# A change to a kernel

A Trainium2 kernel in raw Bass for eight cores. Each change is traced through the code before it is run; then its result is given, and at the end why.

## The inputs

From the reference program:

~~~python
kernel_name = 'mk_xattn_ffn_d1_seqx_r2_94c7ef'
~~~

The reference program's inputs, by name, type and shape, before any split over the cores:

~~~text
x: float32 [16, 224, 512]
ctx_1024: float32 [16, 750, 512]
mask_BxS2_ik0: int32 [16, 750]
L0_xattn_Wq: float32 [512, 512]
L0_xattn_bq: float32 [512]
L0_xattn_Wk: float32 [512, 512]
L0_xattn_bk: float32 [512]
L0_xattn_Wv: float32 [512, 512]
L0_xattn_bv: float32 [512]
L0_xattn_Wo: float32 [512, 512]
L0_xattn_bo: float32 [512]
L0_ffn_w_gate: float32 [2048, 512]
L0_ffn_w_up: float32 [2048, 512]
L0_ffn_w_down: float32 [512, 2048]
~~~

## The kernel

This version passes the check below. Parts that the changes do not touch are left out, as marked.

~~~python
from contextlib import ExitStack, contextmanager
import concourse.bass as bass
from concourse import mybir
ALU = mybir.AluOpType
ACT = mybir.ActivationFunctionType
AX = mybir.AxisListType
F32 = mybir.dt.float32
F32R = mybir.dt.float32r
BF16 = mybir.dt.bfloat16
I16 = mybir.dt.int16
I32 = mybir.dt.int32
CORES = 8
P = 128
BATCH, SQ, SK, H = 16, 224, 750, 512
B = BATCH // CORES
NH, HD = 16, 32
INNER = 2048
# ... lines 18 to 24 stand in the diff
STARTS = [SK - WIN, SK - 2 * WIN, SK - 3 * WIN, 0]
OVERLAP = 4 * WIN - SK
# ... lines 27 to 31 left out
SCALE = HD ** -0.5
MASKED = -(2.0 ** 100)
# ... lines 34 to 39 stand in the diff
FFN_WEIGHTS = ("gate", "up", "down")
HALF = INNER // 2
# ... lines 42 to 47 stand in the diff
def cleared_semaphores(nc, tag):
    taken = []
    def sem(name):
        taken.append(nc.alloc_semaphore(name=tag + name))
        return taken[-1]
# ... lines 53 to 56 left out
class Ternary:
    def __init__(self, nc, c, d, ctx):
        sem = lambda n: ctx.enter_context(nc.semaphore("t_" + n))
# ... lines 60 to 64 left out
        self.done = [[sem(f"done{m}_{k}") for k in range(CHUNKS)] for m in range(3)]
    def raw(self, m, k):
        return self.c["raw"][m % 2][:, k * CF:(k + 1) * CF]
    def load(self, sp, m, k):
        if m == 2:
            sp.wait_ge(self.done[0][k], 1)
# ... lines 71 to 76 left out
    def total_of(self, m):
        return self.c["bank"][6][:, 480 + CHUNKS * m:480 + CHUNKS * (m + 1)]
    def total(self, pe, m):
        pe.wait_ge(self.summed, CHUNKS * (m + 1))
        self.nc.tensor.matmul(self.total_of(m), self.c["ones"][:], self.c["part"][:, m, :], start=True, stop=True,
                              skip_group_check=True).then_inc(self.totalled, 1)
    def mean(self, dve, m):
# ... lines 84 to 87 left out
        nc.vector.tensor_scalar(c["wmean"][:, m:m + 1], c["wsum"][:, m:m + 1], 1.0 / (INNER * H), 1e-5,
                                ALU.mult, ALU.max).then_inc(self.mean_chain, 1)
        dve.wait_ge(self.mean_chain, 2 * m + 2)
        nc.vector.reciprocal(c["winv"][:, m:m + 1], c["wmean"][:, m:m + 1]).then_inc(self.inverted, 1)
    def integers(self, act, m, k):
        act.wait_ge(self.inverted, m + 1)
        self.nc.scalar.activation(self.chunk(m, k).bitcast(I16), self.raw(m, k), ACT.Copy,
                                  scale=self.c["winv"][:, m:m + 1]).then_inc(self.scaled[k], 1)
    def signs(self, dve, m, k):
        dve.wait_ge(self.scaled[k], 1)
        t = self.chunk(m, k)
        self.nc.vector.tensor_scalar(t, t.bitcast(I16), -1.0, 1.0, ALU.max, ALU.min).then_inc(self.done[m][k], 1)
    def ternary(self, dve, m, k):
        t, nth = self.chunk(m, k), CHUNKS * m + k + 1
        dve.wait_ge(self.inverted, m + 1)
        self.nc.vector.tensor_scalar(t.bitcast(I16), self.raw(m, k), self.c["winv"][:, m:m + 1], 1.0,
                                     ALU.mult, ALU.min).then_inc(self.rounded, 1)
        dve.wait_ge(self.rounded, nth)
        self.nc.vector.tensor_scalar(t, t.bitcast(I16), -1.0, None, ALU.max).then_inc(self.done[m][k], 1)
    def ready(self, pe, m):
        for k in range(CHUNKS):
            pe.wait_ge(self.done[m][k], 1)
    def chunk(self, m, k):
        return self.flat(m)[:, k * CF:(k + 1) * CF]
# ... lines 112 to 147 stand in the diff
        self.xq_turned, self.xq_placed = sem("xq_turned"), sem("xq_placed")
        self.gu_ready, self.sl_ready, self.h_ready = sem("gu_ready"), sem("sl_ready"), sem("h_ready")
        self.chain_b, self.hq_ready, self.dq_ready = sem("chain_b"), sem("hq_ready"), sem("dq_ready")
        self.h_scaled = [sem(f"h_scaled{g}") for g in range(2)]
        self.h_rest_placed = sem("h_rest_placed")
        self.h_turned, self.h_placed, self.d_ready, self.y_ready = sem("h_turned"), sem("h_placed"), sem("d_ready"), sem("y_ready")
# ... lines 154 to 192 stand in the diff
            pe.wait_ge(self.xq_placed, t + 1)
        if t == 0 and n == 0:
# ... lines 195 to 274 stand in the diff
        self.nc.vector.drain()
        self.nc.vector.bn_aggr(self.mv[:], self.stats[:]).then_inc(self.chain_a, 1)
        dve.wait_ge(self.chain_a, self.CA * t + 1)
        self.nc.vector.tensor_scalar(self.veps[:], self.mv[:, 1:2], EPS, None, ALU.add).then_inc(self.veps_ready, 1)
    def scaled(self, dve, t):
        dve.wait_ge(self.rstd_ready, t + 1)
        self.nc.vector.tensor_scalar(self.xn, self.x1[t], self.mv[:, 0:1], self.rstd[:], ALU.subtract, ALU.mult).then_inc(self.chain_a, 1)
        dve.wait_ge(self.chain_a, self.CA * t + 2)
        self.nc.vector.tensor_reduce(self.amax[:], self.xn, AX.X, ALU.max, apply_absolute_value=True).then_inc(self.chain_a, 1)
    def quantised(self, dve, t):
        dve.wait_ge(self.tern.mean_chain, 4)
        dve.wait_ge(self.chain_a, self.CA * t + 3)
# ... lines 287 to 293 stand in the diff
        at_least(dve, self.xq_turned, t - 1)
        self.nc.vector.tensor_scalar(self.xq[t % 2].bitcast(I16), self.xn, self.qs[:, 1:2], 127.0, ALU.mult, ALU.min).then_inc(self.xq_scaled, 1)
        dve.wait_ge(self.xq_scaled, t + 1)
# ... lines 297 to 340 stand in the diff
            for t in range(TILES):
                self.biased(pool, t)
        if n == 4:
            self.power(pool, 0)
# ... lines 345 to 351 stand in the diff
        self.power(pool, 3)
# ... lines 353 to 360 left out
    def pe_main(self, pe):
        self.gate_up(pe, 0, 0)
        self.gate_up(pe, 0, 1)
        self.project(pe, 2)
        self.gate_up(pe, 0, 2)
        self.turn_x(pe, 1)
        self.gate_up(pe, 0, 3)
        for t in range(1, TILES):
            self.gate_up(pe, t, 0)
            if t == 1:
# ... lines 371 to 379 stand in the diff
        self.turn_h(pe, TILES - 1, 0)
        self.turn_h(pe, TILES - 1, 1)
        self.down_last(pe)
# ... lines 383 to 389 stand in the diff
        self.silu(act, 0, 1)
        tern.integers(act, 2, 0)
        self.silu(act, 0, 2)
        self.place_x(act, 1)
        tern.integers(act, 2, 1)
        self.silu(act, 0, 3)
        tern.integers(act, 2, 2)
# ... lines 397 to 410 stand in the diff
        self.place_first(act)
        self.place_h(act, TILES - 1, 1)
# ... lines 413 to 425 left out
    def dve_main(self, dve):
        for t in range(TILES):
# ... lines 428 to 434 stand in the diff
            self.largest(dve, t, 1)
            if t == 1:
                self.tern.signs(dve, 2, 3)
            if t in (1, 2):
# ... lines 439 to 453 stand in the diff
            if t == TILES - 1:
# ... lines 455 to 464 left out
class Attention:
    def __init__(self, nc, c, d, ctx):
        sem = lambda n: ctx.enter_context(nc.semaphore("a_" + n))
        self.nc, self.c, self.d = nc, c, d
        bank = c["bank"]
        self.pK, self.pX, self.pQ, self.pV = bank[0:4], bank[4:8], bank[4:8], bank[4:8]
# ... lines 471 to 479 left out
        self.stat_done, self.veps_ready, self.rstd_ready = sem("stat_done"), sem("veps_ready"), sem("rstd_ready")
# ... lines 481 to 503 left out
    def load_x(self, sp, b):
        c, d = self.c, self.d
        at = slice(2 * b * H, 2 * (b + 1) * H)
        sp.dma_start(c["x"][:, at], d["x"][:, at]).then_inc(self.x_loaded[b], 16)
    def load_mask(self, sp, w, loaded):
        sp.wait_ge(self.constant, 7)
        for b in range(B):
            sp.dma_start(self.c["mask_i"][0:P:HD, b, :], self.d["mask"][b:b + 1, STARTS[w]:STARTS[w] + WIN].to_broadcast([P // HD, WIN])).then_inc(loaded, 16)
    def next_loads(self, sp):
# ... lines 513 to 517 left out
        self.load_mask(sp, 0, self.mask_loaded)
# ... lines 519 to 525 stand in the diff
    def pool_constants(self, pool):
        nc, c = self.nc, self.c
        nc.gpsimd.memset(c["ident"][:], 0.0).then_inc(self.constant, 1)
        pool.wait_ge(self.constant, 1)
        nc.gpsimd.affine_select(out=c["ident"][:], in_=c["ident"][:], compare_op=ALU.not_equal, fill=1.0,
                                base=0, pattern=[[-1, P]], channel_multiplier=1).then_inc(self.constant, 1)
        nc.gpsimd.memset(c["half"][:], -0.5).then_inc(self.constant, 1)
# ... lines 533 to 535 left out
        nc.gpsimd.memset(c["mxs"][:], 0.0).then_inc(self.constant, 1)
# ... lines 537 to 543 stand in the diff
                                  accum_out=self.c["early"][:]).then_inc(self.counted, 1)
# ... lines 545 to 548 left out
    def norm(self, dve):
        nc, c = self.nc, self.c
        for j in range(TILES):
            dve.wait_ge(self.x_loaded[j // 2], 16)
            nc.vector.bn_stats(c["stats"][:, j, :], c["x"][:, j * H:(j + 1) * H])
        nc.vector.drain()
        for j in range(TILES):
            ins = nc.vector.bn_aggr(c["mv"][:, j, :], c["stats"][:, j, :])
        ins.then_inc(self.stat_done, 1)
        dve.wait_ge(self.stat_done, 1)
        nc.vector.tensor_scalar(c["veps"][:], c["mv"][:, :, 1], EPS, None, ALU.add).then_inc(self.veps_ready, 1)
        dve.wait_ge(self.constant, 7)
        nc.vector.tensor_copy(c["ident_bf"][:], c["ident"][:]).then_inc(self.ident_bf_done, 1)
# ... lines 562 to 564 left out
        nc.vector.tensor_reduce(c["pick1"][:], c["pick4"][:].rearrange("p (t q) -> p q t", t=PARTS), AX.X, ALU.add).then_inc(self.picked, 1)
# ... lines 566 to 569 left out
            nc.vector.tensor_scalar(c["xhat"][:, j * H:(j + 1) * H], c["x"][:, j * H:(j + 1) * H], c["mv"][:, j, 0:1], c["rstd"][:, j:j + 1],
                                    ALU.subtract, ALU.mult).then_inc(c["normed"], 1)
# ... lines 572 to 591 left out
    def largest(self, dve, i, b, g, mx):
        dve.wait_ge(self.s_ready, i + 1)
        out = mx[:, b, :, 4 * g:4 * g + 4].rearrange("q a j -> q j a")
        self.nc.vector.tensor_reduce(out, self.pS.rearrange("q j (a k) -> q j a k", a=2), AX.X, ALU.max, negate=True).then_inc(self.max_done, 1)
    def parts(self, dve, b, done):
        nc, c = self.nc, self.c
        at_least(dve, self.max_done, done)
        of = c["mx"][:, b].rearrange("q a (g j) -> q a j g", j=4)
        rest = c["mx_rest"][:, b].rearrange("q a (g j) -> q a j g", j=4)
        to = [c["mxs"][:, b].rearrange("q a (j r) -> q a j r", r=HD)[:, :, :, t * QUADS:(t + 1) * QUADS] for t in range(PARTS)]
        nc.vector.tensor_copy(to[0], of).then_inc(self.parted, 1)
        dve.wait_ge(self.parted, 4 * b + 1)
        nc.vector.tensor_tensor(rest, of, to[0], ALU.subtract).then_inc(self.parted, 1)
        nc.vector.tensor_tensor(to[1], of, to[0], ALU.subtract).then_inc(self.parted, 1)
# ... lines 606 to 610 left out
    def normalise(self, dve, n):
# ... lines 612 to 615 left out
        dve.wait_ge(self.inverted, n + 1)
# ... lines 617 to 623 stand in the diff
        for half in range(2):
            of = slice(half * KC // 2, (half + 1) * KC // 2)
            self.nc.scalar.activation(self.c["wq_parts"][0][:, of], self.c["wq"][:, of], ACT.Copy).then_inc(self.wq_high, 1)
    def wq_to_low(self, dve, half):
        dve.wait_ge(self.wq_high, half + 1)
        of = slice(half * KC // 2, (half + 1) * KC // 2)
        self.nc.vector.tensor_tensor(self.c["wq_parts"][1][:, of], self.c["wq"][:, of], self.c["wq_parts"][0][:, of].bitcast(F32),
                                     ALU.subtract).then_inc(self.wq_low, 1)
    def wv_to_high(self, act):
        act.wait_ge(self.wv_loaded, 16)
        self.nc.scalar.activation(self.c["wv_parts"][0], self.c["wv"], ACT.Copy).then_inc(self.wv_high, 1)
# ... lines 635 to 637 left out
    def ctx_to_high(self, act):
        act.wait_ge(self.k_ready, KC)
        self.nc.scalar.activation(self.c["ctx_parts"][0], self.c["ctxT"], ACT.Copy).then_inc(self.ctx_high, 1)
    def ctx_to_low(self, dve):
        dve.wait_ge(self.ctx_high, 1)
        dve.wait_ge(self.k_ready, KC)
# ... lines 644 to 651 stand in the diff
        act.wait_ge(self.bias_loaded, 16)
        self.nc.scalar.activation(self.c["qT"][:, m, :], self.pQ[m][:, 0:TOK], ACT.Identity,
                                  bias=self.c["bias"][:, m:m + 1]).then_inc(self.q_taken, 1)
    def exponentials(self, act, n, half):
# ... lines 656 to 658 left out
        at_least(act, self.o_ready, n - 1)
        self.nc.scalar.activation(self.c["p"][n % 2][:, half], self.pE[:, :, half * SQ:(half + 1) * SQ], ACT.Exp, scale=SCALE,
                                  bias=self.c["mcol"][:, B * b + half:B * b + half + 1]).then_inc(self.p_ready, 1)
    def turn(self, pe, j):
# ... lines 663 to 670 stand in the diff
            pe.wait_ge(self.wq_high, 2)
# ... lines 672 to 674 left out
        for i, (a, b) in enumerate(PRODUCTS):
            for k in range(KC):
                if m == 0 and a == 1 and k % 2 == 0:
                    pe.wait_ge(self.wq_low, k // 2 + 1)
                ins = self.nc.tensor.matmul(self.pQ[m][:, 0:TOK], self.c["wq_parts"][a][:, k, m * P:(m + 1) * P], self.c["xT_parts"][b][:, k, :],
                                            start=(i == 0 and k == 0), stop=(i == 2 and k == KC - 1))
        ins.then_inc(self.q_ready, 1)
    def pe_keys(self, pe, k):
        pe.wait_ge(self.ctx_loaded[k], 16)
        for m in range(KC):
            ins = self.nc.tensor.matmul(self.pK[m][:, 0:KEYS], self.c["wk"][:, k, m * P:(m + 1) * P], self.c["ctxT"][:, k, :],
                                        start=(k == 0), stop=(k == KC - 1))
            if k == KC - 1:
                ins.then_inc(self.k_ready, 1)
    def pe_values(self, pe, j, ks):
# ... lines 690 to 696 left out
        for k in ks:
            for i, (a, b) in enumerate(PRODUCTS):
                ins = self.nc.tensor.matmul(self.pV[j][0:CH, :], self.c["ctx_parts"][a][:, k, j * CH:(j + 1) * CH], self.c["wv_parts"][b][:, k, :],
# ... lines 700 to 702 left out
    def turn_mask(self, pe, written):
        pe.wait_ge(self.mask_ready, written)
        for j in range(2 * B):
            ins = self.nc.tensor.matmul(self.pM[:, j:j + 1], self.c["mbias"][0:1, j // 2, 0, (j % 2) * CH:(j % 2 + 1) * CH],
                                        self.c["ones_bf"][0:1, 0:1], start=True, stop=True, skip_group_check=True)
        ins.then_inc(self.col_ready, 1)
    def scores(self, pe, i, b, g):
# ... lines 710 to 718 left out
        for a in range(2):
            at = b * SQ + a * QT
            for j in range(4):
                ins = self.nc.tensor.matmul(self.pS[:, j, a * WIN:(a + 1) * WIN], c["qT"][rows_of(j), g, at:at + QT],
                                            c["kT"][rows_of(j), g, b * WIN:(b + 1) * WIN], start=False, stop=True, skip_group_check=True)
        ins.then_inc(self.s_ready, 1)
    def turn_maxima(self, pe, b):
# ... lines 726 to 729 left out
        for a in range(2):
            at = b * SQ + a * QT
            ins = self.nc.tensor.transpose(self.pN[:, at:at + QT], self.c["mxs"][:, b, a, :], self.c["ident_bf"][0:QT, 0:QT])
        ins.then_inc(self.nm_turned, 1)
    def turned_scores(self, pe, n):
# ... lines 735 to 740 left out
        for half in range(2):
            at = b * WIN + half * CH
# ... lines 743 to 745 left out
            for j in range(4):
                ins = self.nc.tensor.matmul(self.pE[:, j, half * SQ:(half + 1) * SQ], c["pick"][rows_of(j), g, :],
                                            c["nmT"][rows_of(j), b, :], start=False, stop=True, skip_group_check=True)
        ins.then_inc(self.e_ready, 1)
    def weigh(self, pe, n):
# ... lines 751 to 757 left out
        for half in range(2):
            for j in range(4):
                at = (4 * g + j) * HD
                self.nc.tensor.matmul(out[rows_of(j), 0:SQ], c["v"][:, 2 * b + half, at:at + HD], c["p"][n % 2][:, half, j, :],
                                      start=(half == 0), stop=(half == 1), skip_group_check=True)
        for half in range(2):
            for j in range(4):
                ins = self.nc.tensor.matmul(out[rows_of(j), SQ:2 * SQ], c["ones"][0:CH, 0:HD], c["p"][n % 2][:, half, j, :],
# ... lines 766 to 785 left out
    sem = lambda n: ctx.enter_context(nc.semaphore("f_" + n))
# ... lines 787 to 979 left out
                            nc.vector.tensor_tensor(c["oT"][:, g, b * SQ:(b + 1) * SQ], kept_o[:, 0:SQ], c["rs"][:, n % 2, :], ALU.mult)
# ... lines 981 to 1053 left out
def build(nc, d):
    c = {}
    with ExitStack() as ctx:
        def keep(name, shape, dtype):
            c[name] = ctx.enter_context(nc.sbuf_tensor(name + "_kept", shape, dtype))
            return c[name]
        def under(name, columns):
            with nc.sbuf_tensor(name + "_kept", [P, columns], F32R) as part:
                c[name] = part[:]
        sem = lambda n: ctx.enter_context(nc.semaphore("c_" + n))
# ... lines 1064 to 1070 left out
        keep("half", [P, TILES], F32)
        keep("bias", [P, 2 * KC], F32)
        keep("bo", [P, H], F32)
        keep("bv", [CH, H], F32)
        keep("mask_i", [P, B, WIN], I32)
        keep("mbias", [P, B, 2, WIN], BF16)
# ... lines 1077 to 1086 stand in the diff
        keep("mxs", [QT, B, 2, P], BF16)
        keep("nmT", [P, B, SQ], BF16)
        keep("rs", [P, 2, SQ], F32)
# ... lines 1090 to 1096 stand in the diff
        keep("v", [CH, 2 * B, H], F32)
# ... lines 1098 to 1102 left out
        c["down"] = c["shared"][:, 0:2 * KC * H].bitcast(BF16).rearrange("p (a n) -> p a n", a=IC)
# ... lines 1104 to 1110 stand in the diff
        keep("wv_or_o", [P, KC * H], F32)
        c["wv"] = c["wv_or_o"][:].rearrange("p (c n) -> p c n", c=KC)
        c["oT"] = c["wv_or_o"][:, 0:KC * TOK].rearrange("p (c t) -> p c t", c=KC)
        keep("raw0", [P, FREE], F32)
        under("q_high", KC * (H + TOK))
        keep("raw1", [P, FREE], F32)
        c["raw"] = [c["raw0"][:], c["raw1"][:]]
# ... lines 1118 to 1120 left out
        c["gate"] = keep("gate_bf", [P, KC, INNER], BF16)[:]
# ... lines 1122 to 1129 left out
        c["banks"] = ctx.enter_context(nc.psum_tensor("banks", [P, 8, 512], F32))
# ... lines 1131 to 1133 left out
        def tile(name, shape, dtype):
            return ctx.enter_context(nc.sbuf_tensor("m_" + name, shape, dtype))
# ... lines 1136 to 1154 left out
def kernel(**inputs):
# ... lines 1156 to 1158 left out
    a = {short: np.asarray(inputs[name]) for short, name in _NAMES.items()}
    def by_rows(w):
        return np.ascontiguousarray(w.reshape(-1, P, w.shape[1]).transpose(1, 0, 2).reshape(P, -1))
    shared = {"w" + n: by_rows(a["w" + n]) for n in "qvo"}
    shared.update({n: by_rows(a[n].T) for n in FFN_WEIGHTS})
    shared["bias"] = np.ascontiguousarray(np.concatenate([a["b" + n].reshape(KC, P).T for n in "qk"], axis=1))
    shared.update({n: np.ascontiguousarray(a[n].reshape(1, H)) for n in ("bv", "bo")})
    maps = []
    for core in range(CORES):
# ... lines 1168 to 1174 stand in the diff
    nc = bacc.Bacc("TRN2", target_bir_lowering=False, num_devices=CORES)
    d = {n[3:]: nc.dram_tensor(n, v.shape, mybir.dt.from_np(v.dtype), kind="ExternalInput").ap() for n, v in maps[0].items()}
    d["out"] = nc.dram_tensor("out_0", (TOK, H), F32, kind="ExternalOutput").ap()
    build(nc, d)
    r = run_bass_kernel_spmd(nc, maps, core_ids=list(range(CORES)))
    return np.concatenate([r.results[core]["out_0"].reshape(B, SQ, H) for core in range(CORES)], axis=0)
~~~

## The check

Each version is built for the chip and then run in the instruction-level simulator with its race detector on. The run must end, and the outputs must be finite and agree with the reference within bounds. A version can fail by a data race, a semaphore race, a deadlock, NaN or inf, wrong values, a read of memory that it has not written, or a refusal by the build. The simulator fills memory that was never written with NaN and refuses most reads of bytes that still belong to an earlier tile.

## Change 1, to the kernel above

~~~diff
--- before.py
+++ after.py
@@ -18,7 +18,8 @@
 KC, IC = H // P, INNER // P
 TOK = B * SQ
 QT = SQ // 2
-TILES = TOK // QT
+AT, ROWS = (0, 128, 192, 320), (128, 64, 128, 128)
+TILES, SMALL = len(AT), 1
 WIN = 192
 CH = WIN // 2
 KEYS = B * WIN
@@ -34,6 +35,7 @@
 MAGIC = 12582912.0
 EPS = 1e-5
 NBLK = INNER // 512
+BLOCKS, PIECES, RESULTS, SCALES = (4, 2, 4, 4), (2, 1, 2, 2), (1, 2, 1, 2), (8, 7, 8, 8)
 FREE = INNER * H // P
 CHUNKS = 4
 CF = FREE // CHUNKS
@@ -42,6 +44,8 @@
 def at_least(eng, sem, value):
     if value > 0:
         eng.wait_ge(sem, value)
+def total_of(counts, t):
+    return sum(counts[:t])
 def rows_of(j):
     return slice(j * HD, (j + 1) * HD)
 @contextmanager
@@ -112,36 +116,37 @@
     def flat(self, m):
         return self.c[FFN_WEIGHTS[m]].rearrange("p a n -> p (a n)")
 class Ffn:
-    CA, CB = 7, 8
+    CA = 7
     def __init__(self, nc, c, d, tern, ctx, tile):
         sem = lambda n: ctx.enter_context(nc.semaphore("m_" + n))
         self.nc, self.c, self.d, self.tern, self.att = nc, c, d, tern, None
-        room = c["raw"][1][0:QT]
+        room = c["raw"][1]
         take = lambda at, n: room[:, at:at + n]
         self.h = take(0, INNER)
         self.sl = [take(INNER + i * 512, 512) for i in range(2)]
         self.hq = [take(INNER + 1024 + i * INNER // 2, INNER // 2).bitcast(BF16) for i in range(2)]
         self.y = [take(2 * INNER + 1024 + i * H, H) for i in range(2)]
         at = 2 * INNER + 1024 + 2 * H
-        self.hi = take(at + IC * QT // 2, INNER // 2).bitcast(I16)
-        self.hqT = c["raw"][1][:, at:at + IC * QT // 2].bitcast(BF16).rearrange("p (k t) -> p k t", t=QT)
+        self.hi = take(at + IC * P // 2, INNER // 2).bitcast(I16)
+        self.hqT = take(at, IC * P // 2).bitcast(BF16).rearrange("p (k t) -> p k t", t=P)
         spare = c["late_x"]
-        self.xn = spare[0:QT, 0:H]
-        self.xq = [spare[0:QT, H + i * H // 2:H + (i + 1) * H // 2].bitcast(BF16) for i in range(2)]
-        self.xqT = [spare[:, 2 * H + i * KC * QT // 2:2 * H + (i + 1) * KC * QT // 2].bitcast(BF16)
+        self.xn = spare[:, 0:H]
+        self.xq = [spare[:, H + i * H // 2:H + (i + 1) * H // 2].bitcast(BF16) for i in range(2)]
+        self.xqT = [spare[:, 2 * H + i * KC * P // 2:2 * H + (i + 1) * KC * P // 2].bitcast(BF16)
                     .rearrange("p (c t) -> p c t", c=KC) for i in range(2)]
         self.x1 = [c["x"][:, t * H:(t + 1) * H] for t in range(TILES)]
-        self.unused = tile("unused", [QT, 1], F32)
-        self.stats, self.mv = tile("stats", [QT, 6], F32), tile("mv", [QT, 2], F32)
-        self.veps, self.rstd = tile("veps", [QT, 1], F32), tile("rstd", [QT, 1], F32)
-        self.amax, self.clip, self.qs = tile("amax", [QT, 1], F32), tile("clip", [QT, 1], F32), tile("qs", [QT, 2], F32)
-        self.gu, self.dq = ([tile(f"{n}{t}", [QT, k], F32) for t in range(TILES)] for n, k in (("gu", 2), ("dq", 1)))
-        self.hmax, self.hclip, self.hs = tile("hmax", [QT, NBLK + 1], F32), tile("hclip", [QT, 1], F32), tile("hs", [QT, 2], F32)
+        self.unused = tile("unused", [P, 1], F32)
+        self.stats, self.mv = tile("stats", [P, 6], F32), tile("mv", [P, 2], F32)
+        self.veps, self.rstd = tile("veps", [P, 1], F32), tile("rstd", [P, 1], F32)
+        self.amax, self.clip, self.qs = tile("amax", [P, 1], F32), tile("clip", [P, 1], F32), tile("qs", [P, 2], F32)
+        self.gu, self.dq = ([tile(f"{n}{t}", [P, k], F32) for t in range(TILES)] for n, k in (("gu", 2), ("dq", 1)))
+        self.hmax, self.hclip, self.hs = tile("hmax", [P, NBLK + 1], F32), tile("hclip", [P, 1], F32), tile("hs", [P, 2], F32)
         bank = c["bank"]
         self.pT, self.pX, self.pG, self.pU, self.pD = bank[6], bank[7], bank[0:2], bank[2:4], bank[5]
         self.pH, self.pH0, self.pH1 = (bank[i].bitcast(BF16).rearrange("p (k t) -> p k t", t=P) for i in (4, 6, 7))
-        self.turned_x = self.pT.bitcast(BF16)[:, 0:KC * QT].rearrange("p (c t) -> p c t", c=KC)
-        self.a_ready = sem("a_ready")
+        self.turned_x = self.pT.bitcast(BF16)[:, 0:KC * P].rearrange("p (c t) -> p c t", c=KC)
+        self.swapped = self.pT[:, 496:498]
+        self.a_ready, self.hmax_swapped = sem("a_ready"), sem("hmax_swapped")
         self.x_biased, self.x1_ready, self.chain_a = sem("x_biased"), sem("x1_ready"), sem("chain_a")
         self.veps_ready, self.rstd_ready = sem("veps_ready"), sem("rstd_ready")
         self.xq_scaled, self.xq_ready = sem("xq_scaled"), sem("xq_ready")
@@ -154,39 +159,49 @@
         self.y_stored = [sem(f"y_stored{i}") for i in range(2)]
     def store(self, sp):
         for t in range(TILES - 1):
-            sp.wait_ge(self.y_ready, t + 1)
-            sp.dma_start(self.d["out"][t * QT:(t + 1) * QT, :], self.y[t % 2]).then_inc(self.y_stored[t % 2], 16)
+            sp.wait_ge(self.y_ready, total_of(RESULTS, t + 1))
+            out = self.d["out"][AT[t]:AT[t] + ROWS[t], :]
+            if t != SMALL:
+                sp.dma_start(out, self.y[t % 2]).then_inc(self.y_stored[t % 2], 16)
+            else:
+                for g in range(2):
+                    sp.dma_start(out[:, g * H // 2:(g + 1) * H // 2], self.y[t % 2][64 * g:64 * g + 64, 0:H // 2]).then_inc(self.y_stored[t % 2], 16)
         self.store_last(sp, 0)
     def all_stored(self, sp):
         sp.wait_ge(self.y_stored[0], 16 * TILES // 2)
-        sp.wait_ge(self.y_stored[1], 16 * (TILES // 2 + 1))
+        sp.wait_ge(self.y_stored[1], 16 * TILES)
     def store_last(self, eng, g):
-        eng.wait_ge(self.y_ready, TILES + g)
+        eng.wait_ge(self.y_ready, total_of(RESULTS, TILES - 1) + g + 1)
         at = slice(g * H // 2, (g + 1) * H // 2)
-        eng.dma_start(self.d["out"][(TILES - 1) * QT:TILES * QT, at], self.y[(TILES - 1) % 2][:, at]).then_inc(self.y_stored[1], 16)
+        eng.dma_start(self.d["out"][AT[TILES - 1]:TOK, at], self.y[(TILES - 1) % 2][:, at]).then_inc(self.y_stored[1], 16)
     def biased(self, pool, t):
         pool.wait_ge(self.c["bo_loaded"], 16)
         pool.wait_ge(self.c["normed"], TILES)
-        self.nc.gpsimd.tensor_tensor(self.x1[t], self.x1[t], self.c["bo"][0:QT, :], ALU.add).then_inc(self.x_biased, 1)
+        self.nc.gpsimd.tensor_tensor(self.x1[t], self.x1[t], self.c["bo"][:], ALU.add).then_inc(self.x_biased, 1)
     def power(self, pool, t):
         pool.wait_ge(self.veps_ready, t + 1)
         pool.wait_ge(self.x_biased, TILES)
-        self.nc.gpsimd.tensor_tensor(self.rstd[:], self.veps[:], self.c["half"][0:QT, 0:1], ALU.pow).then_inc(self.rstd_ready, 1)
+        self.nc.gpsimd.tensor_tensor(self.rstd[:], self.veps[:], self.c["half"][:, 0:1], ALU.pow).then_inc(self.rstd_ready, 1)
     def project(self, pe, t):
         pe.wait_ge(self.c["wo_loaded"], 16)
         if self.att:
             pe.wait_ge(self.att["o_taken"], QUADS if t < 2 else UNITS)
         at_least(pe, self.x1_ready, t)
         for k in range(KC):
-            ins = self.nc.tensor.matmul(self.pX[0:QT, :], self.c["oT"][:, k, t * QT:(t + 1) * QT], self.c["wo"][:, k, :],
-                                        start=(k == 0), stop=(k == KC - 1))
+            if t != SMALL:
+                ins = self.nc.tensor.matmul(self.pX, self.c["oT"][:, k, AT[t]:AT[t] + P], self.c["wo"][:, k, :],
+                                            start=(k == 0), stop=(k == KC - 1))
+            else:
+                for g in range(2):
+                    ins = self.nc.tensor.matmul(self.pX[64 * g:64 * g + 64, :], self.c["oT"][:, k, AT[t]:AT[t] + 64], self.c["wo"][:, k, :],
+                                                start=(k == 0), stop=(k == KC - 1), skip_group_check=True)
         ins.then_inc(self.a_ready, 1)
     def turn_x(self, pe, t):
         pe.wait_ge(self.xq_ready, t + 1)
         at_least(pe, self.xq_placed, t)
         pe.wait_ge(self.tern.mean_chain, 5)
         for k in range(KC):
-            ins = self.nc.tensor.transpose(self.turned_x[:, k, :], self.xq[t % 2][:, k * P:(k + 1) * P], self.c["ident_bf"][0:QT, 0:QT])
+            ins = self.nc.tensor.transpose(self.turned_x[:, k, :], self.xq[t % 2][:, k * P:(k + 1) * P], self.c["ident_bf"][:])
         ins.then_inc(self.xq_turned, 1)
     def gate_up(self, pe, t, n):
         if n == 0:
@@ -195,80 +210,99 @@
             self.tern.ready(pe, 1)
             if self.att:
                 pe.wait_ge(self.att["p_ready"], 2 * UNITS)
-        at_least(pe, self.h_ready, NBLK * t + n - 1)
+        at_least(pe, self.h_ready, total_of(BLOCKS, t) + n - 1)
         for pout, w in ((self.pG, self.c["gate"]), (self.pU, self.c["up"])):
             for k in range(KC):
-                ins = self.nc.tensor.matmul(pout[n % 2][0:QT, :], self.xqT[t % 2][:, k, :], w[:, k, n * 512:(n + 1) * 512],
-                                       start=(k == 0), stop=(k == KC - 1))
+                if t != SMALL:
+                    ins = self.nc.tensor.matmul(pout[n % 2], self.xqT[t % 2][:, k, :], w[:, k, n * 512:(n + 1) * 512],
+                                                start=(k == 0), stop=(k == KC - 1))
+                else:
+                    for g in range(2):
+                        at = g * HALF + n * 512
+                        ins = self.nc.tensor.matmul(pout[n % 2][64 * g:64 * g + 64, :], self.xqT[t % 2][:, k, 64 * g:64 * g + 64], w[:, k, at:at + 512],
+                                                    start=(k == 0), stop=(k == KC - 1), skip_group_check=True)
         ins.then_inc(self.gu_ready, 1)
     def hidden_bank(self, t, g):
         return (self.pH, self.pH0)[g if t == TILES - 1 else 0]
     def turn_h(self, pe, t, g):
-        pe.wait_ge(self.hq_ready, 2 * t + g + 1)
+        pe.wait_ge(self.hq_ready, total_of(PIECES, t) + g + 1)
         if g == 0 or t == TILES - 1:
-            at_least(pe, self.h_placed, 2 * t)
+            at_least(pe, self.h_placed, total_of(PIECES, t))
             pe.wait_ge(self.xq_placed, min(t + 1, TILES))
             if t == TILES - 1:
                 pe.wait_ge(self.x1_ready, TILES)
             if self.att:
                 pe.wait_ge(self.att["o_taken"], UNITS)
         else:
-            pe.wait_ge(self.h_placed, 2 * t + 1)
+            pe.wait_ge(self.h_placed, total_of(PIECES, t) + 1)
         for k in range(8):
             at = (8 * g + k) * P
             out = self.pH1 if (t, g) == (TILES - 1, 0) and k >= 4 else self.hidden_bank(t, g)
-            ins = self.nc.tensor.transpose(out[:, k, 0:QT], self.hq[t % 2][:, at:at + P], self.c["ident_bf"][0:QT, 0:QT])
+            ins = self.nc.tensor.transpose(out[:, k, :], self.hq[t % 2][:, at:at + P], self.c["ident_bf"][:])
         ins.then_inc(self.h_turned, 1)
+    def swap_maxima(self, pe):
+        pe.wait_ge(self.chain_b, total_of(SCALES, SMALL) + BLOCKS[SMALL])
+        for g in range(2):
+            ins = self.nc.tensor.matmul(self.swapped[64 * g:64 * g + 64, :], self.c["ident"][:, 64 * (1 - g):64 * (1 - g) + 64], self.hmax[:, 0:2],
+                                        start=True, stop=True, skip_group_check=True)
+        ins.then_inc(self.hmax_swapped, 1)
     def down(self, pe, t):
         if t == 0:
             self.tern.ready(pe, 2)
-        pe.wait_ge(self.h_placed, 2 * t + 2)
-        at_least(pe, self.y_ready, t)
+        pe.wait_ge(self.h_placed, total_of(PIECES, t + 1))
+        at_least(pe, self.y_ready, total_of(RESULTS, t))
         for k in range(IC):
-            ins = self.nc.tensor.matmul(self.pD[0:QT, :], self.hqT[:, k, :], self.c["down"][:, k, :], start=(k == 0), stop=(k == IC - 1))
+            if t != SMALL:
+                ins = self.nc.tensor.matmul(self.pD, self.hqT[:, k, :], self.c["down"][:, k, :], start=(k == 0), stop=(k == IC - 1))
+            else:
+                half = 64 * (k // 8)
+                for g in range(2):
+                    ins = self.nc.tensor.matmul(self.pD[64 * g:64 * g + 64, 0:H // 2], self.hqT[:, k % 8, half:half + 64],
+                                                self.c["down"][:, k, g * H // 2:(g + 1) * H // 2],
+                                                start=(k == 0), stop=(k == IC - 1), skip_group_check=True)
         ins.then_inc(self.d_ready, 1)
     def down_last(self, pe):
         t = TILES - 1
-        pe.wait_ge(self.y_ready, t)
-        pe.wait_ge(self.h_ready, NBLK * TILES)
+        pe.wait_ge(self.y_ready, total_of(RESULTS, t))
+        pe.wait_ge(self.h_ready, total_of(BLOCKS, TILES))
         for part in range(2):
-            pe.wait_ge(self.h_placed, 2 * t + part + 1)
+            pe.wait_ge(self.h_placed, total_of(PIECES, t) + part + 1)
             pe.wait_ge(self.h_rest_placed, 1)
             for g, out in enumerate((self.pD, self.pG[0])):
                 for k in range(part * IC // 2, (part + 1) * IC // 2):
-                    ins = self.nc.tensor.matmul(out[0:QT, 0:H // 2], self.hqT[:, k, :], self.c["down"][:, k, g * H // 2:(g + 1) * H // 2],
+                    ins = self.nc.tensor.matmul(out[:, 0:H // 2], self.hqT[:, k, :], self.c["down"][:, k, g * H // 2:(g + 1) * H // 2],
                                                 start=(k == 0), stop=(k == IC - 1))
                 if part == 1:
                     ins.then_inc(self.d_ready, 1)
     def place_x(self, act, t):
         act.wait_ge(self.xq_turned, t + 1)
-        at_least(act, self.gu_ready, NBLK * (t - 1))
+        at_least(act, self.gu_ready, total_of(BLOCKS, t - 1) if t else 0)
         self.nc.scalar.activation(self.xqT[t % 2], self.turned_x, ACT.Copy).then_inc(self.xq_placed, 1)
     def silu(self, act, t, n):
-        act.wait_ge(self.gu_ready, NBLK * t + n + 1)
-        at_least(act, self.h_ready, NBLK * t + n - 1)
-        self.nc.scalar.activation(self.sl[n % 2], self.pG[n % 2][0:QT, :], ACT.Silu, scale=self.gu[t][:, 0:1]).then_inc(self.sl_ready, 1)
+        act.wait_ge(self.gu_ready, total_of(BLOCKS, t) + n + 1)
+        at_least(act, self.h_ready, total_of(BLOCKS, t) + n - 1)
+        self.nc.scalar.activation(self.sl[n % 2], self.pG[n % 2], ACT.Silu, scale=self.gu[t][:, 0:1]).then_inc(self.sl_ready, 1)
     def place_h(self, act, t, g):
-        act.wait_ge(self.h_turned, 2 * t + g + 1)
+        act.wait_ge(self.h_turned, total_of(PIECES, t) + g + 1)
         if g == 0:
             at_least(act, self.d_ready, t)
-        self.nc.scalar.activation(self.hqT[:, 8 * g:8 * g + 8, :], self.hidden_bank(t, g)[:, :, 0:QT], ACT.Copy).then_inc(self.h_placed, 1)
+        self.nc.scalar.activation(self.hqT[:, 8 * g:8 * g + 8, :], self.hidden_bank(t, g), ACT.Copy).then_inc(self.h_placed, 1)
     def place_first(self, act):
-        act.wait_ge(self.h_turned, 2 * TILES - 1)
+        act.wait_ge(self.h_turned, total_of(PIECES, TILES - 1) + 1)
         act.wait_ge(self.d_ready, TILES - 1)
-        self.nc.scalar.activation(self.hqT[:, 0:4, :], self.pH[:, 0:4, 0:QT], ACT.Copy).then_inc(self.h_placed, 1)
+        self.nc.scalar.activation(self.hqT[:, 0:4, :], self.pH[:, 0:4, :], ACT.Copy).then_inc(self.h_placed, 1)
     def place_second(self, dve):
-        dve.wait_ge(self.h_turned, 2 * TILES - 1)
+        dve.wait_ge(self.h_turned, total_of(PIECES, TILES - 1) + 1)
         dve.wait_ge(self.d_ready, TILES - 1)
-        self.nc.vector.tensor_copy(self.hqT[:, 4:8, :], self.pH1[:, 4:8, 0:QT]).then_inc(self.h_rest_placed, 1)
+        self.nc.vector.tensor_copy(self.hqT[:, 4:8, :], self.pH1[:, 4:8, :]).then_inc(self.h_rest_placed, 1)
     def scale_h(self, act, t, g):
-        act.wait_ge(self.chain_b, self.CB * t + self.CB)
+        act.wait_ge(self.chain_b, total_of(SCALES, t + 1))
         self.nc.scalar.activation(self.hi[:, g * HALF:(g + 1) * HALF], self.h[:, g * HALF:(g + 1) * HALF], ACT.Copy,
                                   scale=self.hs[:, 1:2]).then_inc(self.h_scaled[g], 1)
     def residual(self, dve, t):
         dve.wait_ge(self.a_ready, t + 1)
         dve.wait_ge(self.x_biased, t + 1)
-        self.nc.vector.tensor_tensor(self.x1[t], self.pX[0:QT, :], self.x1[t], ALU.add).then_inc(self.x1_ready, 1)
+        self.nc.vector.tensor_tensor(self.x1[t], self.pX, self.x1[t], ALU.add).then_inc(self.x1_ready, 1)
     def moments(self, dve, t):
         dve.wait_ge(self.x1_ready, t + 1)
         self.nc.vector.bn_stats(self.stats[:], self.x1[t])
@@ -287,7 +321,7 @@
         self.nc.vector.tensor_scalar(self.clip[:], self.amax[:], 1e-5, None, ALU.max).then_inc(self.chain_a, 1)
         dve.wait_ge(self.chain_a, self.CA * t + 4)
         self.nc.vector.reciprocal(self.qs[:, 0:1], self.clip[:]).then_inc(self.chain_a, 1)
-        self.nc.vector.tensor_scalar(self.gu[t][:], self.c["wmean"][0:QT, 0:2], self.clip[:], 1.0 / 127.0, ALU.mult, ALU.mult).then_inc(self.chain_a, 1)
+        self.nc.vector.tensor_scalar(self.gu[t][:], self.c["wmean"][:, 0:2], self.clip[:], 1.0 / 127.0, ALU.mult, ALU.mult).then_inc(self.chain_a, 1)
         dve.wait_ge(self.chain_a, self.CA * t + 6)
         self.nc.vector.tensor_scalar(self.qs[:, 1:2], self.qs[:, 0:1], 127.0, None, ALU.mult).then_inc(self.chain_a, 1)
         dve.wait_ge(self.chain_a, self.CA * t + 7)
@@ -297,44 +331,59 @@
         self.nc.vector.tensor_copy(self.xq[t % 2], self.xq[t % 2].bitcast(I16)).then_inc(self.xq_ready, 1)
     def gated(self, dve, t, n):
         if n in (0, 2):
-            at_least(dve, self.hq_ready, 2 * t - 1 + n // 2 if t else 0)
-        dve.wait_ge(self.sl_ready, NBLK * t + n + 1)
-        self.nc.vector.tensor_tensor(self.h[:, n * 512:(n + 1) * 512], self.sl[n % 2], self.pU[n % 2][0:QT, :], ALU.mult).then_inc(self.h_ready, 1)
+            at_least(dve, self.hq_ready, min(total_of(PIECES, t - 1) + 1 + n // 2, total_of(PIECES, t)) if t else 0)
+        dve.wait_ge(self.sl_ready, total_of(BLOCKS, t) + n + 1)
+        self.nc.vector.tensor_tensor(self.h[:, n * 512:(n + 1) * 512], self.sl[n % 2], self.pU[n % 2], ALU.mult).then_inc(self.h_ready, 1)
     def largest(self, dve, t, n):
-        dve.wait_ge(self.h_ready, NBLK * t + n + 1)
+        dve.wait_ge(self.h_ready, total_of(BLOCKS, t) + n + 1)
         self.nc.vector.tensor_reduce(self.hmax[:, n:n + 1], self.h[:, n * 512:(n + 1) * 512], AX.X, ALU.max,
                                 apply_absolute_value=True).then_inc(self.chain_b, 1)
     def hidden_scale(self, dve, t):
-        done = self.CB * t + NBLK
+        done = total_of(SCALES, t) + BLOCKS[t]
         dve.wait_ge(self.tern.mean_chain, 6)
         dve.wait_ge(self.chain_b, done)
-        self.nc.vector.tensor_reduce(self.hmax[:, NBLK:NBLK + 1], self.hmax[:, 0:NBLK], AX.X, ALU.max).then_inc(self.chain_b, 1)
+        found = self.hmax[:, 0:NBLK]
+        if t == SMALL:
+            dve.wait_ge(self.hmax_swapped, 1)
+            found = self.hmax[:, 2:4]
+            self.nc.vector.tensor_tensor(found, self.hmax[:, 0:2], self.swapped, ALU.max).then_inc(self.chain_b, 1)
+            done += 1
+            dve.wait_ge(self.chain_b, done)
+        self.nc.vector.tensor_reduce(self.hmax[:, NBLK:NBLK + 1], found, AX.X, ALU.max).then_inc(self.chain_b, 1)
         dve.wait_ge(self.chain_b, done + 1)
         self.nc.vector.tensor_scalar(self.hclip[:], self.hmax[:, NBLK:NBLK + 1], self.gu[t][:, 1:2], 1e-5, ALU.mult, ALU.max).then_inc(self.chain_b, 1)
         dve.wait_ge(self.chain_b, done + 2)
         self.nc.vector.reciprocal(self.hs[:, 0:1], self.hclip[:]).then_inc(self.chain_b, 1)
-        self.nc.vector.tensor_scalar(self.dq[t][:], self.hclip[:], self.c["wmean"][0:QT, 2:3], 1.0 / 127.0, ALU.mult, ALU.mult).then_inc(self.dq_ready, 1)
+        self.nc.vector.tensor_scalar(self.dq[t][:], self.hclip[:], self.c["wmean"][:, 2:3], 1.0 / 127.0, ALU.mult, ALU.mult).then_inc(self.dq_ready, 1)
         dve.wait_ge(self.chain_b, done + 3)
         self.nc.vector.tensor_scalar(self.hs[:, 1:2], self.hs[:, 0:1], self.gu[t][:, 1:2], 127.0, ALU.mult, ALU.mult).then_inc(self.chain_b, 1)
     def quantised_h(self, dve, t, g):
-        dve.wait_ge(self.h_scaled[g], t + 1)
-        at_least(dve, self.h_turned, 2 * (t - 2) + g + 1)
+        dve.wait_ge(self.h_scaled[g], t + 1 if g == 0 or t < SMALL else t)
+        if t >= 2 and g < PIECES[t - 2]:
+            dve.wait_ge(self.h_turned, total_of(PIECES, t - 2) + g + 1)
         at = slice(g * HALF, (g + 1) * HALF)
         self.nc.vector.tensor_scalar(self.hq[t % 2][:, at], self.hi[:, at], 127.0, None, ALU.min).then_inc(self.hq_ready, 1)
     def result(self, dve, t):
         dve.wait_ge(self.d_ready, t + 1)
         dve.wait_ge(self.dq_ready, t + 1)
         at_least(dve, self.y_stored[t % 2], 16 * (t // 2))
-        self.nc.vector.scalar_tensor_tensor(out=self.y[t % 2], in0=self.pD[0:QT, :], scalar=self.dq[t][:], in1=self.x1[t],
-                                       op0=ALU.mult, op1=ALU.add).then_inc(self.y_ready, 1)
+        if t != SMALL:
+            self.nc.vector.scalar_tensor_tensor(out=self.y[t % 2], in0=self.pD, scalar=self.dq[t][:], in1=self.x1[t],
+                                                op0=ALU.mult, op1=ALU.add).then_inc(self.y_ready, 1)
+        else:
+            for g in range(2):
+                of = slice(64 * g, 64 * g + 64)
+                self.nc.vector.scalar_tensor_tensor(out=self.y[t % 2][of, 0:H // 2], in0=self.pD[of, 0:H // 2], scalar=self.dq[t][of, :],
+                                                    in1=self.x1[t][of, g * H // 2:(g + 1) * H // 2],
+                                                    op0=ALU.mult, op1=ALU.add).then_inc(self.y_ready, 1)
     def result_last(self, dve, g):
         t = TILES - 1
         dve.wait_ge(self.d_ready, TILES + g)
         dve.wait_ge(self.dq_ready, TILES)
-        dve.wait_ge(self.y_stored[1], 16 * (TILES // 2 - 1))
+        dve.wait_ge(self.y_stored[1], 16 * RESULTS[SMALL])
         at = slice(g * H // 2, (g + 1) * H // 2)
         out = (self.pD, self.pG[0])[g]
-        self.nc.vector.scalar_tensor_tensor(out=self.y[t % 2][:, at], in0=out[0:QT, 0:H // 2], scalar=self.dq[t][:], in1=self.x1[t][:, at],
+        self.nc.vector.scalar_tensor_tensor(out=self.y[t % 2][:, at], in0=out[:, 0:H // 2], scalar=self.dq[t][:], in1=self.x1[t][:, at],
                                             op0=ALU.mult, op1=ALU.add).then_inc(self.y_ready, 1)
     def pool_early(self, pool, n):
         if n == 0:
@@ -345,7 +394,7 @@
         if n == 5:
             self.power(pool, 1)
     def scale_last(self, dve):
-        dve.wait_ge(self.chain_b, self.CB * TILES)
+        dve.wait_ge(self.chain_b, total_of(SCALES, TILES))
         self.nc.vector.tensor_scalar(self.hi[:, HALF:], self.h[:, HALF:], self.hs[:, 1:2], 127.0, ALU.mult, ALU.min).then_inc(self.h_scaled[1], 1)
     def pool_main(self, pool):
         self.power(pool, 2)
@@ -371,9 +420,14 @@
                 self.project(pe, 3)
             self.gate_up(pe, t, 1)
             self.turn_h(pe, t - 1, 0)
-            self.gate_up(pe, t, 2)
-            self.turn_h(pe, t - 1, 1)
-            self.gate_up(pe, t, 3)
+            if t == SMALL:
+                self.turn_h(pe, t - 1, 1)
+                self.swap_maxima(pe)
+            else:
+                self.gate_up(pe, t, 2)
+                if t - 1 != SMALL:
+                    self.turn_h(pe, t - 1, 1)
+                self.gate_up(pe, t, 3)
             if t < TILES - 1:
                 self.turn_x(pe, t + 1)
             self.down(pe, t - 1)
@@ -383,7 +437,7 @@
     def act_early(self, act, n):
         if n == 7:
             self.place_x(act, 0)
-            self.nc.scalar.activation(self.unused[:], self.c["half"][0:QT, 0:1], ACT.Silu)
+            self.nc.scalar.activation(self.unused[:], self.c["half"][:, 0:1], ACT.Silu)
     def act_main(self, act):
         tern = self.tern
         self.silu(act, 0, 0)
@@ -397,14 +451,18 @@
         self.scale_h(act, 0, 0)
         for t in range(1, TILES):
             self.silu(act, t, 0)
-            self.scale_h(act, t - 1, 1)
+            if t - 1 != SMALL:
+                self.scale_h(act, t - 1, 1)
             self.silu(act, t, 1)
             self.place_h(act, t - 1, 0)
-            if t == 1:
+            if t == SMALL:
+                self.place_h(act, t - 1, 1)
                 tern.integers(act, 2, 3)
-            self.silu(act, t, 2)
-            self.place_h(act, t - 1, 1)
-            self.silu(act, t, 3)
+            else:
+                self.silu(act, t, 2)
+                if t - 1 != SMALL:
+                    self.place_h(act, t - 1, 1)
+                self.silu(act, t, 3)
             if t < TILES - 1:
                 self.place_x(act, t + 1)
             self.scale_h(act, t, 0)
@@ -428,7 +486,7 @@
             self.gated(dve, t, 0)
             if t == 0:
                 self.quantised(dve, 1)
-            else:
+            elif t - 1 != SMALL:
                 self.quantised_h(dve, t - 1, 1)
             self.gated(dve, t, 1)
             self.largest(dve, t, 0)
@@ -439,15 +497,17 @@
                 self.quantised(dve, t + 1)
             if t > 1:
                 self.result(dve, t - 2)
-            self.gated(dve, t, 2)
-            self.largest(dve, t, 2)
+            if t != SMALL:
+                self.gated(dve, t, 2)
+                self.largest(dve, t, 2)
             if t == 0:
                 self.tern.signs(dve, 2, 0)
             if t < 2:
                 self.residual(dve, t + 2)
                 self.moments(dve, t + 2)
-            self.gated(dve, t, 3)
-            self.largest(dve, t, 3)
+            if t != SMALL:
+                self.gated(dve, t, 3)
+                self.largest(dve, t, 3)
             self.hidden_scale(dve, t)
             if t < 2:
                 self.scaled(dve, t + 2)
@@ -519,7 +579,7 @@
         sp.dma_start(c["bv"][:], d["bv"].to_broadcast([CH, H])).then_inc(self.bv_loaded, 16)
         sp.dma_start(c["wv"], d["wv"].rearrange("p (c n) -> p c n", c=KC)).then_inc(self.wv_loaded, 16)
     def load_bo(self, sp):
-        sp.dma_start(self.c["bo"][0:QT, :], self.d["bo"].to_broadcast([QT, H])).then_inc(self.c["bo_loaded"], 16)
+        sp.dma_start(self.c["bo"][:], self.d["bo"].to_broadcast([P, H])).then_inc(self.c["bo_loaded"], 16)
     def late_loads(self, sp):
         c, d = self.c, self.d
         sp.dma_start(c["wo"][:], d["wo"].rearrange("p (c n) -> p c n", c=KC)).then_inc(c["wo_loaded"], 16)
@@ -537,7 +597,7 @@
     def pool_power(self, pool):
         pool.wait_ge(self.constant, 7)
         pool.wait_ge(self.veps_ready, 1)
-        self.nc.gpsimd.tensor_tensor(self.c["rstd"][:], self.c["veps"][:], self.c["half"][0:QT, 0:TILES], ALU.pow).then_inc(self.rstd_ready, 1)
+        self.nc.gpsimd.tensor_tensor(self.c["rstd"][:], self.c["veps"][:], self.c["half"][:], ALU.pow).then_inc(self.rstd_ready, 1)
     def count(self, act):
         act.wait_ge(self.row_loaded, 16)
         self.nc.scalar.activation(self.c["scrap_row"], self.c["mask_row"].rearrange("a (b k) -> a b k", b=B)[:, :, 0:STARTS[0]], ACT.Abs,
@@ -617,7 +677,7 @@
         nc.vector.tensor_tensor(c["oT"][:, g, b * SQ:(b + 1) * SQ], self.pO[n % 2][:, 0:SQ], c["rs"][:, n % 2, :], ALU.mult).then_inc(self.o_taken, 1)
     def place_x(self, act, j):
         act.wait_ge(self.turned, j + 1)
-        self.nc.scalar.activation(self.c["xT_parts"][0][:, :, j * QT:(j + 1) * QT], self.pX[j][:, 0:KC * QT].rearrange("p (c t) -> p c t", c=KC),
+        self.nc.scalar.activation(self.c["xT_parts"][0][:, :, AT[j]:AT[j] + ROWS[j]], self.pX[j][:, 0:KC * ROWS[j]].rearrange("p (c t) -> p c t", c=KC),
                                   ACT.Copy).then_inc(self.placed, 1)
     def wq_to_high(self, act):
         act.wait_ge(self.wq_loaded, 16)
@@ -644,8 +704,8 @@
         self.nc.vector.tensor_tensor(self.c["ctx_parts"][1], self.c["ctxT"], self.c["ctx_parts"][0].bitcast(F32), ALU.subtract).then_inc(self.ctx_low, 1)
     def x_low(self, dve, j):
         dve.wait_ge(self.placed, j + 1)
-        at = slice(j * QT, (j + 1) * QT)
-        self.nc.vector.tensor_tensor(self.c["xT_parts"][1][:, :, at], self.pX[j][:, 0:KC * QT].rearrange("p (c t) -> p c t", c=KC),
+        at = slice(AT[j], AT[j] + ROWS[j])
+        self.nc.vector.tensor_tensor(self.c["xT_parts"][1][:, :, at], self.pX[j][:, 0:KC * ROWS[j]].rearrange("p (c t) -> p c t", c=KC),
                                      self.c["xT_parts"][0][:, :, at].bitcast(F32), ALU.subtract).then_inc(self.xT_low, 1)
     def queries(self, act, m):
         act.wait_ge(self.q_ready, m + 1)
@@ -663,8 +723,8 @@
         pe.wait_ge(self.constant, 7)
         pe.wait_ge(self.c["normed"], j + 1)
         for k in range(KC):
-            ins = self.nc.tensor.transpose(self.pX[j][:, k * QT:(k + 1) * QT], self.c["xhat"][:, j * H + k * P:j * H + (k + 1) * P],
-                                           self.c["ident"][0:QT, 0:QT])
+            ins = self.nc.tensor.transpose(self.pX[j][:, k * ROWS[j]:(k + 1) * ROWS[j]], self.c["xhat"][0:ROWS[j], j * H + k * P:j * H + (k + 1) * P],
+                                           self.c["ident"][0:ROWS[j], 0:ROWS[j]])
         ins.then_inc(self.turned, 1)
     def pe_queries(self, pe, m):
         if m == 0:
@@ -1077,10 +1137,10 @@
         keep("mcol", [CH, 2 * B], F32)
         keep("flag", [1, 1], I32)
         keep("early", [1, 1], F32)
-        keep("stats", [QT, TILES, 6], F32)
-        keep("mv", [QT, TILES, 2], F32)
-        keep("veps", [QT, TILES], F32)
-        keep("rstd", [QT, TILES], F32)
+        keep("stats", [P, TILES, 6], F32)
+        keep("mv", [P, TILES, 2], F32)
+        keep("veps", [P, TILES], F32)
+        keep("rstd", [P, TILES], F32)
         keep("mx", [QT, B, 2, NH], F32)
         keep("mx_now", [QT, B, 2, NH], F32)
         keep("mx_rest", [QT, B, 2, NH], F32)
@@ -1090,7 +1150,7 @@
         for name in ("wsum", "wmean", "winv"):
             keep(name, [P, 3], F32)
         keep("part", [P, 3, CHUNKS], F32)
-        keep("x", [QT, TILES * H], F32)
+        keep("x", [P, TILES * H], F32)
         keep("wo", [P, KC, H], F32)
         keep("qT", [P, KC, TOK], F32)
         keep("kT", [P, KC, KEYS], F32)
@@ -1104,7 +1164,7 @@
         c["late_x"] = c["shared"][:, 2 * KC * H:]
         under("turning_low", TILES * H + KC * TOK)
         keep("turning", [P, TILES * H + KC * TOK], F32)
-        c["xhat"] = c["turning"][0:QT, 0:TILES * H]
+        c["xhat"] = c["turning"][:, 0:TILES * H]
         c["xT"] = c["turning"][:, TILES * H:].rearrange("p (c t) -> p c t", c=KC)
         c["p"] = [c["turning"][0:CH, i * 8 * SQ:(i + 1) * 8 * SQ].rearrange("k (a j t) -> k a j t", a=2, j=4) for i in range(2)]
         under("wv_low", KC * H)
@@ -1168,7 +1228,8 @@
         rows = slice(core * B, (core + 1) * B)
         ctx = a["ctx"][rows]
         windows = np.stack([ctx[:, s:s + WIN].transpose(2, 0, 1).reshape(H, KEYS) for s in STARTS])
-        x = a["x"][rows].reshape(TILES, QT, H).transpose(1, 0, 2).reshape(QT, TILES * H)
+        tokens = a["x"][rows].reshape(TOK, H)
+        x = np.concatenate([np.resize(tokens[at:at + n], (P, H)) for at, n in zip(AT, ROWS)], axis=1)
         kc = np.concatenate([a["wk"].reshape(KC, P, H), windows[0].reshape(KC, P, KEYS)], axis=2)
         maps.append({"in_x": np.ascontiguousarray(x), "in_ctx": np.ascontiguousarray(windows), "in_kc": np.ascontiguousarray(kc),
                      "in_mask": np.ascontiguousarray(a["mask"][rows]), **{"in_" + n: v for n, v in shared.items()}})
~~~

### Trace

1. Diff in order.
 - Constants: `AT=(0,128,192,320)`, `ROWS=(128,64,128,128)`, `SMALL=1`, `BLOCKS`, `PIECES`, `RESULTS`, `SCALES`, and a prefix sum `total_of`.
 - `Ffn.__init__`: scratch in `raw[1]` and `late_x` goes to 128 partitions; adds `swapped` (bank 6, columns 496:498) and semaphore `hmax_swapped`.
 - `store`, `result`, `store_last`, `all_stored`: tile 1 is stored as two half-width DMAs.
 - `project`, `gate_up`, `down`: tile 1 runs two 64-partition groups.
 - `turn_h`, `place_h`, `silu`, `gated`, `quantised_h`, `hidden_scale`: counts are re-derived; `swap_maxima` is new.
 - The PE, ACT and DVE loops skip blocks 2, 3 and piece 1 for tile 1.
 - Attention: x transposes use `ROWS[j]`; `x`, `xhat`, `stats`, `rstd` get 128 partitions; the host fills tile 1 with `np.resize`.

2. Scratch sizes. `FREE` = 2048·512/128 = 8192 floats. In `raw[1]`, `at` = 4096+1024+1024 = 6144; `hqT` takes 16·128/2 = 1024, to 7168; `hi` takes 7168..8192. This fits exactly. `late_x` needs 1024+2·256 = 1536 columns; the width of `shared` is on left-out lines, so it is not judged. The larger partition counts cost no bytes per partition.

3. Host and attention. 128+64+128+128 = 448 = `TOK`. `np.resize` of 64 rows to 128 repeats them, so partitions 64..127 hold copies of tile 1. `self.pX[j][:, k * ROWS[j]:...]` ends at 4·128 = 512 floats, one bank. Tile 1 transposes only 64 rows, and `place_x` and `x_low` use the same 256 columns. `project(0)` and `project(1)` need tokens below 192, inside batch 0's 224, so waiting for `QUADS` suffices; tile 2 waits for `UNITS`.

4. Tile 1 values. Group g takes gate/up columns `g * HALF + n * 512` for n = 0, 1, so partitions 0..63 hold hidden 0..1023 and 64..127 hold 1024..2047. After `turn_h(1,0)`, block k%8 columns 0..63 are the first half and 64..127 the second, which is what `half = 64 * (k // 8)` picks. Could the interleaved groups in one bank clear each other? The Trainium skill's PSUM page makes the cleared region one bank by the written 32-partition quadrants; 0..63 and 64..127 share none. Result and store address column half g from partitions 64g. Values agree.

5. Hidden counts. `h_ready` totals are 4, 6, 10, 14. `gate_up(2,0)` waits 6−1 = 5, block (1,0), the last user of `pG[0]`. `silu(2,0)` also waits 5, the last user of `sl[0]`. `hq_ready` totals are 2, 3, 5, 7. `gated(2,2)` waits min(4,3) = 3; `gated(3,2)` waits 5, given by `quantised_h(2,1)` after `gated(3,0)`. `h_scaled[1]` is incremented for tiles 0, 2, 3, and waits are 1, 2, 3. `quantised_h(3,1)` overwrites a half of `hq[1]` that tile 1 never used. `h_turned` runs 2, 3, 5, 7; `place_first` waits 6 and `place_h(3,1)` waits 7. All reachable.

6. Results. `y_ready` totals are 1, 3, 4, then 5 and 6. `result_last` waits `y_stored[1]` ≥ 32, which both of tile 1's DMAs must complete; no third DMA on that semaphore is issued before `result_last`. `all_stored` waits 32 and 64. The two-DMA sharing is harmless because only the full sum is awaited.

7. Deadlock around the swap? At t = 1 PE runs `gate_up(1,0)`, `project(3)`, `gate_up(1,1)`, `turn_h(0,0)`, `turn_h(0,1)`, `swap_maxima`, `turn_x(2)`, `down(0)`. The swap waits `chain_b` ≥ 8+2 = 10, from `largest(1,1)`. DVE's `signs(2,3)` needs ACT's `integers(2,3)`, after `place_h(0,1)`, which needs only `h_turned` 2. `hidden_scale(1)` waits `hmax_swapped` later. No cycle. `chain_b` rises by 2+1+1+1+1+1 = 7 for tile 1, matching `SCALES`.

8. Swap arithmetic. `ident[:, 64 * (1 - g):...]` as stationary operand makes output 64g+i equal row 64(1−g)+i of `hmax[:, 0:2]`. All 128 rows are written. The DVE maximum takes one SBUF and one PSUM input, which is legal, and writes `hmax[:, 2:4]`, which PE does not read.

9. Bank 6. `self.swapped = self.pT[:, 496:498]` shares the bank with `turned_x` (columns 0..255 in floats). Bytes are disjoint. Is the swap's write clear of ACT's `place_x(1)` read? `gate_up(1,0)` waits `xq_placed` ≥ 2 earlier on PE, so that side is closed.

10. Is DVE's read of `swapped` clear of the next `turn_x`? DVE at t = 1 runs `largest(1,1)`, `signs(2,3)`, `quantised(2)`, `residual(3)`, `moments(3)`, then `hidden_scale(1)` with `tensor_tensor(found, self.hmax[:, 0:2], self.swapped, ALU.max)`. PE's `turn_x(2)` follows the swap and waits `xq_ready` ≥ 3, `xq_placed` ≥ 2 and `mean_chain` ≥ 5. The third `xq_ready` comes from `quantised(2)`, issued before `hidden_scale(1)`. None of PE's waits covers the DVE maximum, whose increment is `chain_b` = 11. In the other direction, DVE waits `a_ready` 4 (`project(3)`, earlier on PE), `x1_ready` 4, `mean_chain` 6, `chain_b` 10 and `hmax_swapped` 1; none follows `turn_x(2)`. So PE's transposes into bank 6, on all four quadrants, are unordered with DVE's read there.

11. ACT makes a second pair: `place_x(2)` waits only `xq_turned` ≥ 3 and `gu_ready` ≥ 4 and reads bank 6, also unordered with that DVE read. Do disjoint columns excuse this? The PSUM page says two engines on one bank and quadrant collide even at disjoint columns, reads against reads included. The existing `pe.wait_ge(self.tern.mean_chain, 5)` in `turn_x` keeps transposes away from the totals at columns 480..491, also byte-disjoint; it waits on the mean chain, and the new read at 496:498 got no such wait.

12. Weighing: counts, shapes and values hold; the unseen width of `shared` stays open. The one fault found is the bank conflict on bank 6 between `turn_x(2)` (PE write) and `hidden_scale(1)` (DVE read), with `place_x(2)` beside it. `turn_x(2)` is released about when DVE goes through `residual(3)` and `moments(3)`, and no wait excludes an overlap. If the detector looked only at bytes, the version would likely pass; the forecast is a data race on the PSUM bank.

Verdict before the run: it fails with a data race (chance of passing: 33 in 100).

### Result

The version failed with a data race.

~~~text
PsumBankConflict: PSUM bank conflict (core 0): DVE READ(banks) and the earlier PE WRITE(banks) both use PSUM bank 6, partitions 0-31, and nothing orders them: the earlier instruction is PE instruction #605 and engine DVE is only synchronized with PE instructions through #601.
Prior Instruction I-1558 :  PE Matmult out=[dt.bfloat16@banks_set+6528:[[8192, 128], [1, 128]]] in=[dt.bfloat16@ident_bf_kept_set:[[128, 128], [1, 128]], dt.bfloat16@shared_kept_set+9600:[[11264, 128], [1, 128]]] start_tensor_calc=True stop_tensor_calc=True is_transpose=True tile_size=(128, 128) tile_position=(0, 0)  update:S[m_xq_turned]++1
Current Instruction I-715 : DVE TensorTensor wait:S[m_hmax_swapped]>=1 out=[dt.float32@m_hmax_set+2:[[5, 128], [1, 2]]] in=[dt.float32@m_hmax_set:[[5, 128], [1, 2]], dt.float32@banks_set+3568:[[4096, 128], [1, 2]]] op=AluOpType.max  update:S[m_chain_b]++1
~~~

## Trying a fix

Steps 10 and 11 found this. PE #605 is the last transpose of `turn_x(2)`; #601 is the last matmul of `swap_maxima`. The DVE read at `banks_set+3568` is `swapped`, bank 6 column 496. `turn_x(2)` must wait for `chain_b` 11; `place_x(2)` then follows through `xq_turned`.

~~~diff
--- before.py
+++ after.py
@@ -201,4 +201,6 @@
         at_least(pe, self.xq_placed, t)
         pe.wait_ge(self.tern.mean_chain, 5)
+        if t == SMALL + 1:
+            pe.wait_ge(self.chain_b, total_of(SCALES, SMALL) + BLOCKS[SMALL] + 1)
         for k in range(KC):
             ins = self.nc.tensor.transpose(self.turned_x[:, k, :], self.xq[t % 2][:, k * P:(k + 1) * P], self.c["ident_bf"][:])
~~~

The count is 8 + 2 + 1 = 11, the DVE maximum's own increment, so PE's transposes and ACT's later read both follow it. The new risk is a deadlock, but what DVE needs before that maximum, `project(3)`, `turn_h(0,1)`, the swap and `integers(2,3)`, precedes `turn_x(2)` or does not depend on it. A second fault hidden behind the first, likely in left-out lines, weighs most. Chance of passing: 80 in 100.

The patched version passed the check.

The run confirms that the `chain_b` wait of 11 orders the bank's users without a deadlock; the patched version was not run on a chip. The patch cures the fault. It gives up an overlap: `turn_x(2)`, and `down(0)` behind it on PE, now wait through DVE's `residual(3)`, `moments(3)` and maximum.

## Why change 1 failed

Rule: any two engines touching one PSUM bank × quadrant must be ordered, even at disjoint columns; the Trainium skill's PSUM page says so.

In the passing kernel, `turn_x` had no such late DVE reader; `mean_chain` 5 guarded the totals.

A chip would be harmed if the two overlap: the page gives `PSUM_COLLISION` and wrong data for readers (not run).

The trace in hindsight. Step 10 decided it, and step 11 added the disjoint-column rule; both hold. Step 2's doubt on the width of `shared`, which rested on left-out lines, is settled by the message: its row of 11264 bf16 is 5632 floats, so `late_x` has 5632 − 4096 = 1536 columns, an exact fit. Step 12's doubt whether the detector looks past bytes is settled: it reports by bank and partitions. Step 11's second pair, ACT `place_x(2)` against the same DVE read, is not named by the message; the patched version orders it too, through `xq_turned`. The step's account of `mean_chain` rested partly on left-out lines.

To carry over. When a small new result is put in spare columns of a PSUM bank already in use, check that its write and its read are each ordered with every other engine's accesses, before and after, to that bank in the same quadrants. Ordering the read after the write it reads is not enough.
